# First version of a fused four-batch post-norm attention and mixture-of-experts block in raw Bass, with hand-written semaphores, float32r hi/lo matmuls and hardware loops on all five engines

A Trainium2 kernel in raw Bass, reviewed for correctness before it was run.

## The reference

~~~python
import numpy as np
import jax
import jax.numpy as jnp
def _softmax(x, axis=-1):
    return jax.nn.softmax(x, axis=axis)
def _gelu(x):
    return jax.nn.gelu(x, approximate=True)
def _silu(x):
    return jax.nn.silu(x)
def _sigmoid(x):
    return jax.nn.sigmoid(x)
def _layernorm(x, axis=-1, eps=1e-05):
    m = jnp.mean(x, axis=axis, keepdims=True)
    v = jnp.var(x, axis=axis, keepdims=True)
    return (x - m) / jnp.sqrt(v + eps)
def _scatter_add(tgt, idx, src, axis=0):
    return tgt.at[idx].add(src)
def _segment_sum(src, seg, n):
    return jax.ops.segment_sum(src, seg, n)
kernel_name = 'mk_seq_postln_d1_jaxref_r8_6acab3'
def setup_inputs(seed: int=0):
    np.random.seed(seed)
    _w = jnp.asarray
    def _L0_attn_setup():
        import jax, jax.numpy as jnp
        import numpy as np
        import math
        D_MODEL = 128
        EMB = 128
        key = jax.random.key(seed)
        ks = jax.random.split(key, 9)
        s = 1.0 / math.sqrt(EMB)
        x = jax.random.normal(ks[0], (4, 256, EMB), dtype=jnp.float32)
        W1 = jax.random.uniform(ks[1], (EMB, EMB), minval=-s, maxval=s)
        b1 = jax.random.uniform(ks[2], (EMB,), minval=-s, maxval=s)
        W2 = jax.random.uniform(ks[3], (EMB, EMB), minval=-s, maxval=s)
        b2 = jax.random.uniform(ks[4], (EMB,), minval=-s, maxval=s)
        W3 = jax.random.uniform(ks[5], (EMB, EMB), minval=-s, maxval=s)
        b3 = jax.random.uniform(ks[6], (EMB,), minval=-s, maxval=s)
        W4 = jax.random.uniform(ks[7], (EMB, EMB), minval=-s, maxval=s)
        b4 = jax.random.uniform(ks[8], (EMB,), minval=-s, maxval=s)
        return {'x': x, 'W1': W1, 'b1': b1, 'W2': W2, 'b2': b2, 'W3': W3, 'b3': b3, 'W4': W4, 'b4': b4}
    _L0_attn_in = _L0_attn_setup()
    def _L0_ffn_setup():
        import jax, jax.numpy as jnp
        import numpy as np
        B, S, H = (2, 256, 128)
        E, F, K = (64, 64, 8)
        G, TG = (8, 4)
        SCALE = 2.5
        F_SH = 64
        def _gate(x, gate_w, gate_bias):
            scores = jax.nn.sigmoid(x @ gate_w.T)
            sc = scores + gate_bias[None, :]
            T = x.shape[0]
            group_scores = jax.lax.top_k(sc.reshape(T, G, E // G), 2)[0].sum(-1)
            _, gidx = jax.lax.top_k(group_scores, TG)
            gmask = jnp.zeros((T, G), sc.dtype).at[jnp.arange(T)[:, None], gidx].set(1.0)
            smask = jnp.repeat(gmask, E // G, axis=1)
            masked = jnp.where(smask > 0, sc, -jnp.inf)
            _, tidx = jax.lax.top_k(masked, K)
            tw = jnp.take_along_axis(scores, tidx, axis=1)
            tw = tw / (tw.sum(-1, keepdims=True) + 1e-20)
            return (tidx, tw * SCALE)
        key = jax.random.key(seed)
        ks = jax.random.split(key, 9)
        def w(k, shape, fan_in):
            return jax.random.normal(k, shape, jnp.float32) / np.float32(np.sqrt(fan_in))
        return {'hidden_states': jax.random.normal(ks[0], (B, S, H), jnp.float32), 'gate_w': w(ks[1], (E, H), H), 'gate_bias': jax.random.normal(ks[2], (E,), jnp.float32) * 0.01, 'We_gate': w(ks[3], (E, H, F), H), 'We_up': w(ks[4], (E, H, F), H), 'We_down': w(ks[5], (E, F, H), F), 'Ws_gate': w(ks[6], (H, F_SH), H), 'Ws_up': w(ks[7], (H, F_SH), H), 'Ws_down': w(ks[8], (F_SH, H), F_SH)}
    _L0_ffn_in = _L0_ffn_setup()
    _d = {'L0_attn_x': _L0_attn_in['x'], 'L0_attn_W1': _L0_attn_in['W1'], 'L0_attn_b1': _L0_attn_in['b1'], 'L0_attn_W2': _L0_attn_in['W2'], 'L0_attn_b2': _L0_attn_in['b2'], 'L0_attn_W3': _L0_attn_in['W3'], 'L0_attn_b3': _L0_attn_in['b3'], 'L0_attn_W4': _L0_attn_in['W4'], 'L0_attn_b4': _L0_attn_in['b4'], 'L0_ffn_gate_w': _L0_ffn_in['gate_w'], 'L0_ffn_gate_bias': _L0_ffn_in['gate_bias'], 'L0_ffn_We_gate': _L0_ffn_in['We_gate'], 'L0_ffn_We_up': _L0_ffn_in['We_up'], 'L0_ffn_We_down': _L0_ffn_in['We_down'], 'L0_ffn_Ws_gate': _L0_ffn_in['Ws_gate'], 'L0_ffn_Ws_up': _L0_ffn_in['Ws_up'], 'L0_ffn_Ws_down': _L0_ffn_in['Ws_down']}
    _x0 = _d['L0_attn_x']
    _d['L0_attn_x'] = jax.random.normal(jax.random.fold_in(jax.random.key(seed), 1), (4, 1024, 128), dtype=_x0.dtype)
    del _x0
    return _d
def reference(L0_attn_x, L0_attn_W1, L0_attn_b1, L0_attn_W2, L0_attn_b2, L0_attn_W3, L0_attn_b3, L0_attn_W4, L0_attn_b4, L0_ffn_gate_w, L0_ffn_gate_bias, L0_ffn_We_gate, L0_ffn_We_up, L0_ffn_We_down, L0_ffn_Ws_gate, L0_ffn_Ws_up, L0_ffn_Ws_down):
    def _L0_attn_ref(x, W1, b1, W2, b2, W3, b3, W4, b4):
        import jax, jax.numpy as jnp
        import numpy as np
        import math
        D_MODEL = 128
        EMB = 128
        Q = x @ W1 + b1
        K = x @ W2 + b2
        V = x @ W3 + b3
        scale = 1.0 / math.sqrt(D_MODEL)
        scores = jnp.einsum('bse,bte->bst', Q, K) * scale
        attn = jax.nn.softmax(scores, axis=-1)
        out = jnp.einsum('bst,bte->bse', attn, V)
        return out @ W4 + b4
    def _L0_ffn_ref(hidden_states, gate_w, gate_bias, We_gate, We_up, We_down, Ws_gate, Ws_up, Ws_down):
        import jax, jax.numpy as jnp
        import numpy as np
        B, S, H = (2, 256, 128)
        E, F, K = (64, 64, 8)
        G, TG = (8, 4)
        SCALE = 2.5
        F_SH = 64
        def _gate(x, gate_w, gate_bias):
            scores = jax.nn.sigmoid(x @ gate_w.T)
            sc = scores + gate_bias[None, :]
            T = x.shape[0]
            group_scores = jax.lax.top_k(sc.reshape(T, G, E // G), 2)[0].sum(-1)
            _, gidx = jax.lax.top_k(group_scores, TG)
            gmask = jnp.zeros((T, G), sc.dtype).at[jnp.arange(T)[:, None], gidx].set(1.0)
            smask = jnp.repeat(gmask, E // G, axis=1)
            masked = jnp.where(smask > 0, sc, -jnp.inf)
            _, tidx = jax.lax.top_k(masked, K)
            tw = jnp.take_along_axis(scores, tidx, axis=1)
            tw = tw / (tw.sum(-1, keepdims=True) + 1e-20)
            return (tidx, tw * SCALE)
        b, s, h = hidden_states.shape
        x = hidden_states.reshape(-1, h).astype(jnp.float32)
        tidx, tw = _gate(x, gate_w, gate_bias)
        T = x.shape[0]
        w_dense = jnp.zeros((T, E), tw.dtype).at[jnp.arange(T)[:, None], tidx].add(tw)
        def body(acc, ws):
            wg, wu, wdn, cw = ws
            hmid = jax.nn.silu(x @ wg) * (x @ wu)
            return (acc + cw[:, None] * (hmid @ wdn), None)
        y, _ = jax.lax.scan(body, jnp.zeros_like(x), (We_gate, We_up, We_down, w_dense.T))
        y = y.reshape(b, s, h)
        shared = jax.nn.silu(hidden_states @ Ws_gate) * (hidden_states @ Ws_up) @ Ws_down
        return y + shared
    x = L0_attn_x
    x = _layernorm(x + _L0_attn_ref(x, L0_attn_W1, L0_attn_b1, L0_attn_W2, L0_attn_b2, L0_attn_W3, L0_attn_b3, L0_attn_W4, L0_attn_b4), axis=-1)
    x = _layernorm(x + _L0_ffn_ref(x, L0_ffn_gate_w, L0_ffn_gate_bias, L0_ffn_We_gate, L0_ffn_We_up, L0_ffn_We_down, L0_ffn_Ws_gate, L0_ffn_Ws_up, L0_ffn_Ws_down), axis=-1)
    return x
_drawn_inputs = setup_inputs
def setup_inputs(seed=0):
    import zlib
    import numpy as np
    out = dict(_drawn_inputs(seed))
    spreads = {}
    factors = {'L0_attn_b1': 4.085, 'L0_attn_b2': 8.0}
    for name, (base, spread) in spreads.items():
        noise = np.random.default_rng([zlib.crc32(name.encode()), seed]).standard_normal(out[name].shape)
        drawn = base * np.exp(spread * noise) if base else spread * noise
        out[name] = jnp.asarray(drawn.astype(out[name].dtype))
    for name, factor in factors.items():
        out[name] = (out[name] * factor).astype(out[name].dtype)
    return out
~~~

## The kernel

A first version; none has passed the check yet.

The kernel runs the whole layer on one core: attention, residual layernorm, grouped top-8 routing, 64 experts in pairs plus the shared expert, and a second layernorm. Each engine loops over the batches with its own instruction stream, and cumulative semaphores with batch-indexed thresholds order all work. Large matmuls use float32r operands split into high and low parts, so three fast passes give nearly fp32 accuracy. Expert weights and spread routing weights stream through four-slot rings while PSUM banks 6 and 7 hold the residual seed and the running expert sum.

~~~python
from contextlib import ExitStack
import concourse.bass as bass
from concourse import mybir
F32 = mybir.dt.float32
F32R = mybir.dt.float32r
ALU = mybir.AluOpType
ACT = mybir.ActivationFunctionType
AX = mybir.AxisListType
P = 128
HALF = 512
EPS = 1e-5
ROUTE_SCALE = 2.5
TOP_GROUPS = 4
FAR = 1e30
GONE = -3e38
UNROLL = 4
def block_kernel(nc, x, w_qkvo, b_qkvo, gate_wT, gate_bias, w_pairs, ident_in, lower_in, w_scratch, out):
    B, S, D = x.shape
    E = gate_wT.shape[1]
    F = P // 2
    GROUPS = 8
    NT = S // P
    NH = S // HALF
    TPH = HALF // P
    PAIRS = E // 2
    QP = PAIRS + 1
    STEPS = QP * NH
    SCALE = float(D) ** -0.5
    assert D == P and NH == 2 and E == 64 and w_pairs.shape[0] == QP and PAIRS % UNROLL == 0
    ctx = ExitStack()
    with ctx:
        def sb(name, shape, dt=F32):
            return ctx.enter_context(nc.sbuf_tensor(name, shape, dt))
        ident = sb("ident", [P, P])
        identr = sb("identr", [P, P], F32R)
        lower = sb("lower", [P, GROUPS, GROUPS])
        wq, wk, wv, wo = (sb(n, [P, P]) for n in ("wq", "wk", "wv", "wo"))
        wq_s = sb("wq_s", [P, P])
        bq_s = sb("bq_s", [P, 1])
        bias_cols = sb("bias_cols", [P, 4])
        bo_row = sb("bo_row", [P, P])
        bv_spread = sb("bv_spread", [P, P])
        b_row = sb("b_row", [P, P])
        gwT = sb("gwT", [P, E])
        gbias = sb("gbias", [P, E])
        minus_half = sb("minus_half", [P, TPH])
        x_tok = sb("x_tok", [P, NT, D])
        xT = sb("xT", [P, S])
        qT_hi, qT_lo, kT_hi, kT_lo = (sb(n, [P, S], F32R) for n in ("qT_hi", "qT_lo", "kT_hi", "kT_lo"))
        v_hi = sb("v_hi", [P, NT, D], F32R)
        v_lo = sb("v_lo", [P, NT, D], F32R)
        neg_max = sb("neg_max", [P, NT])
        row_sum = sb("row_sum", [P, NT])
        inv_sum = sb("inv_sum", [P, NT])
        probs = sb("probs", [P, 2, S])
        pT_hi = sb("pT_hi", [P, NT, HALF], F32R)
        pT_lo = sb("pT_lo", [P, NT, HALF], F32R)
        oT = sb("oT", [P, HALF])
        x_b = sb("x_b", [P, NT, D])
        x_res = sb("x_res", [P, NT, D])
        x1 = sb("x1", [P, NT, D])
        bn = sb("bn", [P, NT, 6])
        mv = sb("mv", [P, NT, 2])
        var_eps = sb("var_eps", [P, NT])
        rstd = sb("rstd", [P, NT])
        x1T = sb("x1T", [P, S])
        x1T_hi = sb("x1T_hi", [P, S], F32R)
        x1T_lo = sb("x1T_lo", [P, S], F32R)
        exp_neg = sb("exp_neg", [P, NT, E])
        denom = sb("denom", [P, E])
        sig = sb("sig", [P, E])
        biased = sb("biased", [P, GROUPS, E // GROUPS])
        hi4, lo4 = sb("hi4", [P, GROUPS, 4]), sb("lo4", [P, GROUPS, 4])
        hi2, lo2, mn2, mx2 = (sb(n, [P, GROUPS, 2]) for n in ("hi2", "lo2", "mn2", "mx2"))
        hi1, lo1, mn1, mx1 = (sb(n, [P, GROUPS, 1]) for n in ("hi1", "lo1", "mn1", "mx1"))
        g_score = sb("g_score", [P, GROUPS])
        beats = sb("beats", [P, GROUPS, GROUPS])
        ties = sb("ties", [P, GROUPS, GROUPS])
        ties_low = sb("ties_low", [P, GROUPS, GROUPS])
        beaten = sb("beaten", [P, GROUPS, GROUPS])
        rank = sb("rank", [P, GROUPS])
        g_in = sb("g_in", [P, GROUPS])
        g_out = sb("g_out", [P, GROUPS])
        kept = sb("kept", [P, GROUPS, E // GROUPS])
        masked = sb("masked", [P, GROUPS, E // GROUPS])
        top8 = sb("top8", [P, 8])
        replaced = sb("replaced", [P, E])
        chosen = sb("chosen", [P, E])
        w_raw8 = sb("w_raw8", [P, E])
        w_sum = sb("w_sum", [P, 1])
        w_den = sb("w_den", [P, 1])
        w_inv = sb("w_inv", [P, 1])
        w_tok = sb("w_tok", [P, NT, E])
        wT = sb("wT", [E, S])
        w_raw = sb("w_raw", [P, UNROLL, 3 * P])
        gu_hi = sb("gu_hi", [P, 2, 2 * P], F32R)
        gu_lo = sb("gu_lo", [P, 2, 2 * P], F32R)
        dn_hi = sb("dn_hi", [P, 2, P], F32R)
        dn_lo = sb("dn_lo", [P, 2, P], F32R)
        w_spread = sb("w_spread", [P, UNROLL, S])
        act_g = sb("act_g", [P, 2, HALF])
        gated = sb("gated", [P, 2, HALF])
        hid = sb("hid", [P, 2, HALF])
        hid_hi = sb("hid_hi", [P, 2, HALF], F32R)
        hid_lo = sb("hid_lo", [P, 2, HALF], F32R)
        yT = sb("yT", [P, NH, HALF])
        bn2 = sb("bn2", [P, NT, 6])
        mv2 = sb("mv2", [P, NT, 2])
        var_eps2 = sb("var_eps2", [P, NT])
        rstd2 = sb("rstd2", [P, NT])
        y_out = sb("y_out", [P, NT, D])
        ps = ctx.enter_context(nc.psum_tensor("ps", [P, 8, HALF], F32))
        SCORES = (0, 2)
        TURN = (4, 5)
        PV, PROJ = 6, 7
        GATE, UP, SUM = (0, 1), (2, 3), (6, 7)
        PER, FIRST, sem = {}, {}, {}
        def signal(name, per, first=0):
            PER[name], FIRST[name] = per, first
            sem[name] = ctx.enter_context(nc.semaphore(name))
        for name in ("const_in", "const_dve", "brow_ps", "brow_sb"):
            signal(name, 0)
        signal("x_in", 16)
        for name, per in dict(
            xT_ps=2, xT_a=1, xT_d=1, q_ps=2, k_ps=2, v_ps=2, q_hi=2, k_hi=2, v_hi_sb=2, q_lo=2, k_lo=2, v_lo_sb=2, xb_sb=1,
            score_ps=NT, max_sb=NT, probs_sb=NT, pT_ps=2 * NT, pT_hi_sb=2 * NT, pT_lo_sb=2 * NT,
            pv_ps=NH, oT_sb=NH, proj_ps=NH, inv_sb=NH, res_sb=NT, bn_sb=NT, mv_sb=NT, ve_sb=NH, rstd_sb=NH, x1_sb=NT,
            x1T_ps=2, x1T_sb=2, x1T_hi_sb=2, x1T_lo_sb=2, logit_ps=1, exp_sb=1, w_ready=NT, wT_ps=2, wT_sb=2,
            gu_hi_sb=QP, gu_lo_sb=QP, dn_hi_sb=QP, dn_lo_sb=QP, gu_ps=STEPS, silu_sb=STEPS, m1_sb=STEPS, m2_sb=STEPS,
            hid_hi_sb=STEPS, hid_lo_sb=STEPS, dn_ps=STEPS,
            yT_sb=NH, yt_ps=NH, bn2_sb=NT, mv2_sb=NT, ve2_sb=NH, rstd2_sb=NH,
        ).items():
            signal(name, per)
        signal("y_sb", NT, first=1)
        signal("held", 0)
        signal("wT_out", 16)
        for k in range(UNROLL):
            signal(f"w_in{k}", 16 * (PAIRS // UNROLL) + 16 * (k == 0))
            signal(f"spread_in{k}", 32 * (PAIRS // UNROLL))
        signal("out_done", 16 * NH)
        DVE_ROUTE = 30
        signal("route", DVE_ROUTE * NT)
        def upto(name, b, k):
            return sem[name], b * PER[name] + k + FIRST[name]
        def cols(bank, t):
            return ps[:, bank, t * P:(t + 1) * P]
        def tile(m, t):
            return m[:, t * P:(t + 1) * P]
        def half(m, h):
            return m[:, h * HALF:(h + 1) * HALF]
        def split3(to, lhs, rhs, start=True, stop=True):
            nc.tensor.matmul(to, lhs[0], rhs[0], start=start, stop=False)
            nc.tensor.matmul(to, lhs[0], rhs[1], start=False, stop=False)
            return nc.tensor.matmul(to, lhs[1], rhs[0], start=False, stop=stop)
        def hold(engine):
            engine.sem_inc(sem["held"], 1)
        block = ctx.enter_context(nc.Block())
        N_CONST = 10
        @block.sync
        def _(sp):
            for dst, src in ((ident, ident_in), (wq, w_qkvo[0]), (wk, w_qkvo[1]), (wv, w_qkvo[2]), (wo, w_qkvo[3]), (gwT, gate_wT)):
                sp.dma_start(dst[:, :], src).then_inc(sem["const_in"], 16)
            with nc.allow_non_contiguous_dma(reason="four short bias columns"):
                sp.dma_start(bias_cols[:, :], b_qkvo.rearrange("n d -> d n")).then_inc(sem["const_in"], 16)
            sp.dma_start(lower[:, :, :].rearrange("p a b -> p (a b)"), lower_in.to_broadcast([P, GROUPS * GROUPS])).then_inc(sem["const_in"], 16)
            sp.dma_start(gbias[:, :], gate_bias.to_broadcast([P, E])).then_inc(sem["const_in"], 16)
            sp.dma_start(bo_row[:, :], b_qkvo[3:4, :].to_broadcast([P, D])).then_inc(sem["const_in"], 16)
            def load_pair(b, q, slot):
                sp.dma_start(w_raw[:, slot, :], w_pairs[q, :, :]).then_inc(sem[f"w_in{slot}"], 16)
            def load_spread(b, q, slot):
                for k in range(2):
                    row = w_scratch[b, 2 * q - 2 + k, :].rearrange("(o s) -> o s", o=1)
                    sp.dma_start(w_spread[k * F:(k + 1) * F, slot, :], row.to_broadcast([F, S])).then_inc(sem[f"spread_in{slot}"], 16)
            with sp.Fori(0, B) as b:
                sp.wait_ge(*upto("y_sb", b, 0))
                for q in range(UNROLL):
                    load_pair(b, q, q)
                sp.wait_ge(*upto("wT_out", b, 16))
                for q in range(1, UNROLL):
                    load_spread(b, q, q)
                with sp.Fori(0, PAIRS // UNROLL - 1) as i:
                    for k in range(UNROLL):
                        q = UNROLL * i + UNROLL + k
                        sp.wait_ge(*upto("dn_hi_sb", b, q - UNROLL + 1))
                        sp.wait_ge(*upto("dn_lo_sb", b, q - UNROLL + 1))
                        load_pair(b, q, k)
                        sp.wait_ge(*upto("m2_sb", b, NH * (q - UNROLL + 1)))
                        load_spread(b, q, k)
                q = PAIRS
                sp.wait_ge(*upto("dn_hi_sb", b, q - UNROLL + 1))
                sp.wait_ge(*upto("dn_lo_sb", b, q - UNROLL + 1))
                load_pair(b, q, 0)
                sp.wait_ge(*upto("m2_sb", b, NH * (q - UNROLL + 1)))
                load_spread(b, q, 0)
        @block.tensor
        def _(pe):
            pe.wait_ge(sem["const_in"], 16 * N_CONST)
            pe.wait_ge(sem["const_dve"], 4)
            nc.tensor.matmul(cols(PROJ, 0), bv_spread[:, :], wo[:, :], start=True, stop=True).then_inc(sem["brow_ps"], 1)
            def attention(b):
                pe.wait_ge(*upto("x_in", b, 16))
                pe.wait_ge(*upto("y_sb", b, 0))
                for h in range(NH):
                    for t in range(TPH):
                        mm = nc.tensor.transpose(cols(TURN[h], t), x_tok[:, TPH * h + t, :], ident[:, :])
                    mm.then_inc(sem["xT_ps"], 1)
                for h in range(NH):
                    pe.wait_ge(*upto(("xT_a", "xT_d")[h], b, 1))
                    nc.tensor.matmul(ps[:, SCORES[0] + h, :], wq_s[:, :], half(xT, h), start=True, stop=True).then_inc(sem["q_ps"], 1)
                    nc.tensor.matmul(ps[:, SCORES[1] + h, :], wk[:, :], half(xT, h), start=True, stop=True).then_inc(sem["k_ps"], 1)
                for h in range(NH):
                    for t in range(TPH):
                        mm = nc.tensor.matmul(cols(TURN[h], t), tile(xT, TPH * h + t), wv[:, :], start=True, stop=True)
                    mm.then_inc(sem["v_ps"], 1)
                def scores(j):
                    if j == 0:
                        for n in ("q_hi", "q_lo", "k_hi", "k_lo"):
                            pe.wait_ge(*upto(n, b, 2))
                    if j >= 2:
                        pe.wait_ge(*upto("probs_sb", b, j - 1))
                    for h in range(NH):
                        mm = split3(ps[:, SCORES[j % 2] + h, :], (tile(qT_hi, j), tile(qT_lo, j)), (half(kT_hi, h), half(kT_lo, h)))
                    mm.then_inc(sem["score_ps"], 1)
                def turn_probs(j):
                    pe.wait_ge(*upto("probs_sb", b, j + 1))
                    for h in range(NH):
                        if j == 0:
                            pe.wait_ge(*upto("v_lo_sb", b, h + 1))
                        else:
                            pe.wait_ge(*upto("pT_lo_sb", b, 2 * j - 1 + h))
                        for t in range(TPH):
                            mm = nc.tensor.transpose(cols(TURN[h], t), probs[:, j % 2, (TPH * h + t) * P:(TPH * h + t + 1) * P], ident[:, :])
                        mm.then_inc(sem["pT_ps"], 1)
                def mix(h):
                    pe.wait_ge(*upto("pT_lo_sb", b, 2 * TPH * (h + 1)))
                    if h:
                        pe.wait_ge(*upto("oT_sb", b, h))
                    for t in range(NT):
                        mm = split3(ps[:, PV, :], (v_hi[:, t, :], v_lo[:, t, :]), (pT_hi[:, t, :], pT_lo[:, t, :]), start=(t == 0), stop=(t == NT - 1))
                    mm.then_inc(sem["pv_ps"], 1)
                def project(h):
                    pe.wait_ge(*upto("oT_sb", b, h + 1))
                    if h:
                        pe.wait_ge(*upto("res_sb", b, TPH * h))
                    for t in range(TPH):
                        mm = nc.tensor.matmul(cols(PROJ, t), tile(oT, t), wo[:, :], start=True, stop=True)
                    mm.then_inc(sem["proj_ps"], 1)
                scores(0)
                scores(1)
                for j in range(NT):
                    turn_probs(j)
                    if j + 2 < NT:
                        scores(j + 2)
                    if j == TPH - 1:
                        mix(0)
                    if j == TPH:
                        project(0)
                mix(1)
                project(1)
            def turn_x1(b):
                for h in range(NH):
                    pe.wait_ge(*upto("x1_sb", b, TPH * (h + 1)))
                    for t in range(TPH):
                        mm = nc.tensor.transpose(cols(TURN[h], t), x1[:, TPH * h + t, :], ident[:, :])
                    mm.then_inc(sem["x1T_ps"], 1)
                for h in range(NH):
                    pe.wait_ge(*upto("x1T_sb", b, h + 1))
                    for t in range(TPH):
                        k = TPH * h + t
                        mm = nc.tensor.matmul(ps[:, PROJ, k * E:(k + 1) * E], tile(x1T, k), gwT[:, :], start=True, stop=True)
                mm.then_inc(sem["logit_ps"], 1)
            def turn_weights(b):
                for h in range(NH):
                    pe.wait_ge(*upto("w_ready", b, TPH * (h + 1)))
                    pe.wait_ge(*upto("x1T_lo_sb", b, h + 1))
                    hold(pe)
                    for t in range(TPH):
                        mm = nc.tensor.transpose(ps[0:E, TURN[h], t * P:(t + 1) * P], w_tok[:, TPH * h + t, :], ident[:, :])
                    mm.then_inc(sem["wT_ps"], 1)
            def experts(b):
                def seed(c):
                    pe.wait_ge(*upto("x1T_hi_sb", b, c + 1))
                    pe.wait_ge(*upto("x1T_lo_sb", b, c + 1))
                    nc.tensor.matmul(ps[:, SUM[c], :], identr[:, :], half(x1T_hi, c), start=True, stop=False)
                    nc.tensor.matmul(ps[:, SUM[c], :], identr[:, :], half(x1T_lo, c), start=False, stop=False)
                def gate_up(q, slot, c):
                    if c == 0:
                        pe.wait_ge(*upto("gu_hi_sb", b, q + 1))
                        pe.wait_ge(*upto("gu_lo_sb", b, q + 1))
                    if not (isinstance(q, int) and q == 0):
                        pe.wait_ge(*upto("silu_sb", b, NH * q + c - 1))
                        pe.wait_ge(*upto("m1_sb", b, NH * q + c - 1))
                    rhs = (half(x1T_hi, c), half(x1T_lo, c))
                    split3(ps[:, GATE[c], :], (gu_hi[:, slot, 0:P], gu_lo[:, slot, 0:P]), rhs)
                    split3(ps[:, UP[c], :], (gu_hi[:, slot, P:2 * P], gu_lo[:, slot, P:2 * P]), rhs).then_inc(sem["gu_ps"], 1)
                def down(q, slot, c, stop=False):
                    if c == 0:
                        pe.wait_ge(*upto("dn_hi_sb", b, q + 1))
                        pe.wait_ge(*upto("dn_lo_sb", b, q + 1))
                    pe.wait_ge(*upto("hid_lo_sb", b, NH * q + c + 1))
                    split3(ps[:, SUM[c], :], (dn_hi[:, slot, :], dn_lo[:, slot, :]), (hid_hi[:, c, :], hid_lo[:, c, :]),
                           start=False, stop=stop).then_inc(sem["dn_ps"], 1)
                pe.wait_ge(*upto("exp_sb", b, 1))
                for c in range(NH):
                    seed(c)
                for c in range(NH):
                    gate_up(0, 0, c)
                with pe.Fori(0, PAIRS // UNROLL) as i:
                    for k in range(UNROLL):
                        q = UNROLL * i + 1 + k
                        for c in range(NH):
                            gate_up(q, (k + 1) % 2, c)
                        for c in range(NH):
                            down(q - 1, k % 2, c)
                for c in range(NH):
                    down(PAIRS, PAIRS % 2, c, stop=True)
                for c in range(NH):
                    pe.wait_ge(*upto("yT_sb", b, c + 1))
                    for t in range(TPH):
                        mm = nc.tensor.transpose(cols(TURN[c], t), yT[:, c, t * P:(t + 1) * P], ident[:, :])
                    mm.then_inc(sem["yt_ps"], 1)
            with pe.Fori(0, B) as b:
                attention(b)
                turn_x1(b)
                turn_weights(b)
                experts(b)
        @block.scalar
        def _(act):
            act.wait_ge(sem["const_in"], 16 * N_CONST)
            act.wait_ge(sem["const_dve"], 4)
            def copy(to, of):
                return nc.scalar.activation(to, of, ACT.Copy)
            def attention(b):
                act.wait_ge(*upto("xT_ps", b, 1))
                copy(half(xT, 0), ps[:, TURN[0], :]).then_inc(sem["xT_a"], 1)
                for h in range(NH):
                    act.wait_ge(*upto("q_ps", b, h + 1))
                    nc.scalar.activation(half(qT_hi, h), ps[:, SCORES[0] + h, :], ACT.Identity, bias=bq_s[:, 0:1]).then_inc(sem["q_hi"], 1)
                    act.wait_ge(*upto("k_ps", b, h + 1))
                    nc.scalar.activation(half(kT_hi, h), ps[:, SCORES[1] + h, :], ACT.Identity, bias=bias_cols[:, 1:2]).then_inc(sem["k_hi"], 1)
                for h in range(NH):
                    act.wait_ge(*upto("v_ps", b, h + 1))
                    copy(v_hi[:, TPH * h:TPH * (h + 1), :].rearrange("p t d -> p (t d)"), ps[:, TURN[h], :]).then_inc(sem["v_hi_sb"], 1)
                def exps(j):
                    act.wait_ge(*upto("max_sb", b, j + 1))
                    if j >= 2:
                        act.wait_ge(*upto("pT_ps", b, 2 * (j - 1)))
                    nc.scalar.activation(probs[:, j % 2, :], ps[:, SCORES[j % 2]:SCORES[j % 2] + 2, :].rearrange("p a b -> p (a b)"),
                                         ACT.Exp, bias=neg_max[:, j:j + 1], accum_out=row_sum[:, j:j + 1]).then_inc(sem["probs_sb"], 1)
                def probs_hi(j):
                    for h in range(NH):
                        act.wait_ge(*upto("pT_ps", b, 2 * j + h + 1))
                        if j == TPH:
                            act.wait_ge(*upto("pv_ps", b, 1))
                        copy(pT_hi[:, TPH * h:TPH * (h + 1), (j % TPH) * P:(j % TPH + 1) * P],
                             ps[:, TURN[h], :].rearrange("p (t d) -> p t d", d=P)).then_inc(sem["pT_hi_sb"], 1)
                def out_turned(h):
                    act.wait_ge(*upto("pv_ps", b, h + 1))
                    if h:
                        act.wait_ge(*upto("proj_ps", b, h))
                    copy(oT[:, :], ps[:, PV, :]).then_inc(sem["oT_sb"], 1)
                exps(0)
                for j in range(NT):
                    if j + 1 < NT:
                        exps(j + 1)
                    if j == TPH:
                        out_turned(0)
                    probs_hi(j)
                out_turned(1)
            def turned_x1(b):
                for h in range(NH):
                    act.wait_ge(*upto("x1T_ps", b, h + 1))
                    copy(half(x1T, h), ps[:, TURN[h], :]).then_inc(sem["x1T_sb"], 1)
                    copy(half(x1T_hi, h), ps[:, TURN[h], :]).then_inc(sem["x1T_hi_sb"], 1)
                act.wait_ge(*upto("logit_ps", b, 1))
                nc.scalar.activation(exp_neg[:, :, :].rearrange("p t e -> p (t e)"), ps[:, PROJ, :], ACT.Exp, scale=-1.0).then_inc(sem["exp_sb"], 1)
            def turned_weights(b):
                for h in range(NH):
                    act.wait_ge(*upto("wT_ps", b, h + 1))
                    copy(half(wT, h), ps[0:E, TURN[h], :]).then_inc(sem["wT_sb"], 1)
            def experts(b):
                def gu_split(q, raw, slot, loads):
                    act.wait_ge(sem[f"w_in{raw}"], b * PER[f"w_in{raw}"] + 16 * loads)
                    if not is_first_two(q):
                        act.wait_ge(*upto("gu_ps", b, NH * (q - 1)))
                    copy(gu_hi[:, slot, :], w_raw[:, raw, 0:2 * P]).then_inc(sem["gu_hi_sb"], 1)
                def dn_split(q, raw, slot):
                    if not is_first_two(q):
                        act.wait_ge(*upto("dn_ps", b, NH * (q - 1)))
                    copy(dn_hi[:, slot, :], w_raw[:, raw, 2 * P:3 * P]).then_inc(sem["dn_hi_sb"], 1)
                def silu(q, c):
                    act.wait_ge(*upto("gu_ps", b, NH * q + c + 1))
                    if not is_shared(q):
                        act.wait_ge(*upto("m1_sb", b, NH * q + c - 1))
                    nc.scalar.activation(act_g[:, c, :], ps[:, GATE[c], :], ACT.Silu).then_inc(sem["silu_sb"], 1)
                act.wait_ge(*upto("y_sb", b, 0))
                gu_split(0, 0, 0, 1)
                dn_split(0, 0, 0)
                silu(0, 0)
                silu(0, 1)
                gu_split(1, 1, 1, 1)
                def body(i, last=False):
                    for k in range(UNROLL):
                        q = UNROLL * i + 1 + k
                        if not (last and k == UNROLL - 1):
                            gu_split(q + 1, (k + 2) % UNROLL, k % 2, i + (1 if k + 2 < UNROLL else 2))
                        dn_split(q, (k + 1) % UNROLL, (k + 1) % 2)
                        silu(q, 0)
                        silu(q, 1)
                with act.Fori(0, PAIRS // UNROLL - 1) as i:
                    body(i)
                body(PAIRS // UNROLL - 1, last=True)
                for c in range(NH):
                    act.wait_ge(*upto("dn_ps", b, STEPS - 1 + c))
                    copy(yT[:, c, :], ps[:, SUM[c], :]).then_inc(sem["yT_sb"], 1)
            with act.Fori(0, B) as b:
                attention(b)
                turned_x1(b)
                turned_weights(b)
                experts(b)
        @block.gpsimd
        def _(gp):
            gp.wait_ge(sem["brow_sb"], 1)
            def power(to, of):
                return nc.gpsimd.tensor_tensor(to, of, minus_half[:, :], ALU.pow)
            def subtract(to, a, hi):
                return nc.gpsimd.tensor_tensor(to, a, hi.bitcast(F32), ALU.subtract)
            def experts(b):
                def gu_split(q, raw, slot):
                    gp.wait_ge(*upto("gu_hi_sb", b, q + 1))
                    subtract(gu_lo[:, slot, :], w_raw[:, raw, 0:2 * P], gu_hi[:, slot, :]).then_inc(sem["gu_lo_sb"], 1)
                def dn_split(q, raw, slot):
                    gp.wait_ge(*upto("dn_hi_sb", b, q + 1))
                    subtract(dn_lo[:, slot, :], w_raw[:, raw, 2 * P:3 * P], dn_hi[:, slot, :]).then_inc(sem["dn_lo_sb"], 1)
                def hid_split(q, c):
                    gp.wait_ge(*upto("hid_hi_sb", b, NH * q + c + 1))
                    subtract(hid_lo[:, c, :], hid[:, c, :], hid_hi[:, c, :]).then_inc(sem["hid_lo_sb"], 1)
                gu_split(0, 0, 0)
                dn_split(0, 0, 0)
                hid_split(0, 0)
                gu_split(1, 1, 1)
                hid_split(0, 1)
                def body(i, last=False):
                    for k in range(UNROLL):
                        q = UNROLL * i + 1 + k
                        if not (last and k == UNROLL - 1):
                            gu_split(q + 1, (k + 2) % UNROLL, k % 2)
                        dn_split(q, (k + 1) % UNROLL, (k + 1) % 2)
                        hid_split(q, 0)
                        hid_split(q, 1)
                with gp.Fori(0, PAIRS // UNROLL - 1) as i:
                    body(i)
                body(PAIRS // UNROLL - 1, last=True)
            with gp.Fori(0, B) as b:
                gp.wait_ge(*upto("y_sb", b, 0))
                hold(gp)
                gp.dma_start(x_tok[:, :, :], x[b, :, :].rearrange("(t p) d -> p t d", p=P)).then_inc(sem["x_in"], 16)
                gp.wait_ge(*upto("x_in", b, 16))
                nc.gpsimd.tensor_tensor(x_b[:, :, :], x_tok[:, :, :], b_row[:, :].unsqueeze(1).to_broadcast([P, NT, D]), ALU.add).then_inc(sem["xb_sb"], 1)
                for h in range(NH):
                    gp.wait_ge(*upto("ve_sb", b, h + 1))
                    power(rstd[:, TPH * h:TPH * (h + 1)], var_eps[:, TPH * h:TPH * (h + 1)]).then_inc(sem["rstd_sb"], 1)
                gp.wait_ge(*upto("wT_sb", b, 2))
                hold(gp)
                gp.dma_start(w_scratch[b, :, :], wT[:, :]).then_inc(sem["wT_out"], 16)
                experts(b)
                for h in range(NH):
                    gp.wait_ge(*upto("ve2_sb", b, h + 1))
                    power(rstd2[:, TPH * h:TPH * (h + 1)], var_eps2[:, TPH * h:TPH * (h + 1)]).then_inc(sem["rstd2_sb"], 1)
                for h in range(NH):
                    gp.wait_ge(*upto("y_sb", b, TPH * (h + 1)))
                    hold(gp)
                    gp.dma_start(out[b, h * HALF:(h + 1) * HALF, :].rearrange("(t p) d -> p t d", p=P),
                                 y_out[:, TPH * h:TPH * (h + 1), :]).then_inc(sem["out_done"], 16)
            gp.wait_ge(sem["out_done"], 16 * B * NH)
        @block.vector
        def _(ve):
            nc.vector.memset(minus_half[:, :], -0.5).then_inc(sem["y_sb"], 1)
            ve.wait_ge(sem["const_in"], 16 * N_CONST)
            nc.vector.tensor_copy(bv_spread[:, :], bias_cols[:, 2:3].to_broadcast([P, P])).then_inc(sem["const_dve"], 1)
            nc.vector.tensor_copy(identr[:, :], ident[:, :]).then_inc(sem["const_dve"], 1)
            nc.vector.tensor_scalar(wq_s[:, :], wq[:, :], SCALE, None, ALU.mult).then_inc(sem["const_dve"], 1)
            nc.vector.tensor_scalar(bq_s[:, :], bias_cols[:, 0:1], SCALE, None, ALU.mult).then_inc(sem["const_dve"], 1)
            ve.wait_ge(sem["brow_ps"], 1)
            nc.vector.tensor_tensor(b_row[:, :], cols(PROJ, 0), bo_row[:, :], ALU.add).then_inc(sem["brow_sb"], 1)
            def rest(to, of, bias, hi):
                return nc.vector.scalar_tensor_tensor(out=to, in0=of, scalar=bias, in1=hi.bitcast(F32), op0=ALU.add, op1=ALU.subtract)
            def attention(b):
                ve.wait_ge(*upto("xT_ps", b, 2))
                nc.vector.tensor_copy(half(xT, 1), ps[:, TURN[1], :]).then_inc(sem["xT_d"], 1)
                for h in range(NH):
                    ve.wait_ge(*upto("q_hi", b, h + 1))
                    rest(half(qT_lo, h), ps[:, SCORES[0] + h, :], bq_s[:, 0:1], half(qT_hi, h)).then_inc(sem["q_lo"], 1)
                    ve.wait_ge(*upto("k_hi", b, h + 1))
                    rest(half(kT_lo, h), ps[:, SCORES[1] + h, :], bias_cols[:, 1:2], half(kT_hi, h)).then_inc(sem["k_lo"], 1)
                for h in range(NH):
                    ve.wait_ge(*upto("v_hi_sb", b, h + 1))
                    nc.vector.tensor_tensor(v_lo[:, TPH * h:TPH * (h + 1), :].rearrange("p t d -> p (t d)"), ps[:, TURN[h], :],
                                            v_hi[:, TPH * h:TPH * (h + 1), :].rearrange("p t d -> p (t d)").bitcast(F32),
                                            ALU.subtract).then_inc(sem["v_lo_sb"], 1)
                def row_max(j):
                    ve.wait_ge(*upto("score_ps", b, j + 1))
                    nc.vector.tensor_reduce(neg_max[:, j:j + 1], ps[:, SCORES[j % 2]:SCORES[j % 2] + 2, :].rearrange("p a b -> p (a b)"),
                                            AX.X, ALU.max, negate=True).then_inc(sem["max_sb"], 1)
                def probs_lo(j):
                    at = slice((j % TPH) * P, (j % TPH + 1) * P)
                    for h in range(NH):
                        ve.wait_ge(*upto("pT_hi_sb", b, 2 * j + h + 1))
                        nc.vector.tensor_tensor(pT_lo[:, TPH * h:TPH * (h + 1), at], ps[:, TURN[h], :].rearrange("p (t d) -> p t d", d=P),
                                                pT_hi[:, TPH * h:TPH * (h + 1), at].bitcast(F32), ALU.subtract).then_inc(sem["pT_lo_sb"], 1)
                def residual_norm(h):
                    tiles = range(TPH * h, TPH * (h + 1))
                    quad = slice(TPH * h, TPH * (h + 1))
                    ve.wait_ge(*upto("probs_sb", b, TPH * (h + 1)))
                    nc.vector.reciprocal(inv_sum[:, quad], row_sum[:, quad]).then_inc(sem["inv_sb"], 1)
                    ve.wait_ge(*upto("inv_sb", b, h + 1))
                    ve.wait_ge(*upto("proj_ps", b, h + 1))
                    ve.wait_ge(*upto("xb_sb", b, 1))
                    for j in tiles:
                        nc.vector.scalar_tensor_tensor(out=x_res[:, j, :], in0=cols(PROJ, j % TPH), scalar=inv_sum[:, j:j + 1],
                                                       in1=x_b[:, j, :], op0=ALU.mult, op1=ALU.add).then_inc(sem["res_sb"], 1)
                    for j in tiles:
                        ve.wait_ge(*upto("res_sb", b, j + 1))
                        nc.vector.bn_stats(bn[:, j, :], x_res[:, j, :]).then_inc(sem["bn_sb"], 1)
                    for j in tiles:
                        ve.wait_ge(*upto("bn_sb", b, j + 1))
                        hold(ve)
                        nc.vector.bn_aggr(mv[:, j, :], bn[:, j, :]).then_inc(sem["mv_sb"], 1)
                    ve.wait_ge(*upto("mv_sb", b, TPH * (h + 1)))
                    nc.vector.tensor_scalar(var_eps[:, quad], mv[:, quad, 1], EPS, None, ALU.add).then_inc(sem["ve_sb"], 1)
                def normalise(h):
                    ve.wait_ge(*upto("rstd_sb", b, h + 1))
                    for j in range(TPH * h, TPH * (h + 1)):
                        nc.vector.tensor_scalar(x1[:, j, :], x_res[:, j, :], mv[:, j, 0:1], rstd[:, j:j + 1],
                                                ALU.subtract, ALU.mult).then_inc(sem["x1_sb"], 1)
                row_max(0)
                for j in range(NT):
                    if j + 1 < NT:
                        row_max(j + 1)
                    probs_lo(j)
                    if j == TPH + 1:
                        residual_norm(0)
                    if j == TPH + 2:
                        normalise(0)
                residual_norm(1)
                normalise(1)
            def turned_x1(b):
                for h in range(NH):
                    ve.wait_ge(*upto("x1T_hi_sb", b, h + 1))
                    nc.vector.tensor_tensor(half(x1T_lo, h), ps[:, TURN[h], :], half(x1T_hi, h).bitcast(F32), ALU.subtract).then_inc(sem["x1T_lo_sb"], 1)
            def route(b, j):
                links = 0
                def link(instruction):
                    nonlocal links
                    instruction.then_inc(sem["route"], 1)
                    links += 1
                    ve.wait_ge(*upto("route", b, j * DVE_ROUTE + links))
                v = nc.vector
                link(v.tensor_scalar(denom[:, :], exp_neg[:, j, :], 1.0, None, ALU.add))
                link(v.reciprocal(sig[:, :], denom[:, :]))
                link(v.tensor_tensor(biased[:, :, :].rearrange("p g e -> p (g e)"), sig[:, :], gbias[:, :], ALU.add))
                link(v.tensor_tensor(hi4[:, :, :], biased[:, :, 0:4], biased[:, :, 4:8], ALU.max))
                link(v.tensor_tensor(lo4[:, :, :], biased[:, :, 0:4], biased[:, :, 4:8], ALU.min))
                for hi_a, lo_a, hi_b, lo_b, mn, mx, w in ((hi4, lo4, hi2, lo2, mn2, mx2, 2), (hi2, lo2, hi1, lo1, mn1, mx1, 1)):
                    link(v.tensor_tensor(hi_b[:, :, :], hi_a[:, :, 0:w], hi_a[:, :, w:2 * w], ALU.max))
                    link(v.tensor_tensor(mn[:, :, :], hi_a[:, :, 0:w], hi_a[:, :, w:2 * w], ALU.min))
                    link(v.tensor_tensor(mx[:, :, :], lo_a[:, :, 0:w], lo_a[:, :, w:2 * w], ALU.max))
                    link(v.tensor_tensor(lo_b[:, :, :], mn[:, :, :], mx[:, :, :], ALU.max))
                link(v.tensor_tensor(g_score[:, :], hi1[:, :, 0], lo1[:, :, 0], ALU.add))
                other = g_score[:, :].unsqueeze(1).to_broadcast([P, GROUPS, GROUPS])
                own = g_score[:, :].unsqueeze(2).to_broadcast([P, GROUPS, GROUPS])
                link(v.tensor_tensor(beats[:, :, :], other, own, ALU.is_gt))
                link(v.tensor_tensor(ties[:, :, :], other, own, ALU.is_equal))
                link(v.tensor_tensor(ties_low[:, :, :], ties[:, :, :], lower[:, :, :], ALU.mult))
                link(v.tensor_tensor(beaten[:, :, :], beats[:, :, :], ties_low[:, :, :], ALU.add))
                link(v.tensor_reduce(rank[:, :], beaten[:, :, :], AX.X, ALU.add))
                link(v.tensor_scalar(g_in[:, :], rank[:, :], TOP_GROUPS - 0.5, None, ALU.is_lt))
                link(v.tensor_scalar(g_out[:, :], g_in[:, :], FAR, -FAR, ALU.mult, ALU.add))
                link(v.tensor_tensor(kept[:, :, :], biased[:, :, :], g_in[:, :].unsqueeze(2).to_broadcast([P, GROUPS, E // GROUPS]), ALU.mult))
                link(v.tensor_tensor(masked[:, :, :], kept[:, :, :], g_out[:, :].unsqueeze(2).to_broadcast([P, GROUPS, E // GROUPS]), ALU.add))
                flat = masked[:, :, :].rearrange("p g e -> p (g e)")
                hold(ve)
                link(v.max(top8[:, :], flat))
                hold(ve)
                link(v.match_replace(out=replaced[:, :], in_to_replace=top8[:, :], in_values=flat, imm_value=GONE))
                link(v.tensor_tensor(chosen[:, :], replaced[:, :], flat, ALU.not_equal))
                link(v.tensor_tensor(w_raw8[:, :], sig[:, :], chosen[:, :], ALU.mult))
                link(v.tensor_reduce(w_sum[:, :], w_raw8[:, :], AX.X, ALU.add))
                link(v.tensor_scalar(w_den[:, :], w_sum[:, :], 1e-20, None, ALU.add))
                link(v.reciprocal(w_inv[:, :], w_den[:, :]))
                v.tensor_scalar(w_tok[:, j, :], w_raw8[:, :], w_inv[:, 0:1], ROUTE_SCALE, ALU.mult, ALU.mult).then_inc(sem["w_ready"], 1)
                assert links == DVE_ROUTE
            def experts(b):
                def hidden(q, c, spread=None, loads=None):
                    n = NH * q + c
                    ve.wait_ge(*upto("silu_sb", b, n + 1))
                    if not is_shared(q):
                        ve.wait_ge(*upto("m2_sb", b, n - 1))
                    nc.vector.tensor_tensor(gated[:, c, :], act_g[:, c, :], ps[:, UP[c], :], ALU.mult).then_inc(sem["m1_sb"], 1)
                    ve.wait_ge(*upto("m1_sb", b, n + 1))
                    if not is_shared(q):
                        ve.wait_ge(*upto("hid_lo_sb", b, n - 1))
                        ve.wait_ge(sem[f"spread_in{spread}"], b * PER[f"spread_in{spread}"] + 32 * loads)
                        m2 = nc.vector.tensor_tensor(hid[:, c, :], gated[:, c, :], half(w_spread[:, spread, :], c), ALU.mult)
                    else:
                        m2 = nc.vector.tensor_copy(hid[:, c, :], gated[:, c, :])
                    m2.then_inc(sem["m2_sb"], 1)
                    ve.wait_ge(*upto("m2_sb", b, n + 1))
                    if not is_shared(q):
                        ve.wait_ge(*upto("dn_ps", b, n - 1))
                    nc.vector.tensor_copy(hid_hi[:, c, :], hid[:, c, :]).then_inc(sem["hid_hi_sb"], 1)
                hidden(0, 0)
                hidden(0, 1)
                with ve.Fori(0, PAIRS // UNROLL) as i:
                    for k in range(UNROLL):
                        for c in range(NH):
                            hidden(UNROLL * i + 1 + k, c, (k + 1) % UNROLL, i + 1)
                for h in range(NH):
                    quad = slice(TPH * h, TPH * (h + 1))
                    ve.wait_ge(*upto("yt_ps", b, h + 1))
                    for t in range(TPH):
                        nc.vector.bn_stats(bn2[:, TPH * h + t, :], cols(TURN[h], t)).then_inc(sem["bn2_sb"], 1)
                    for t in range(TPH):
                        j = TPH * h + t
                        ve.wait_ge(*upto("bn2_sb", b, j + 1))
                        hold(ve)
                        nc.vector.bn_aggr(mv2[:, j, :], bn2[:, j, :]).then_inc(sem["mv2_sb"], 1)
                    ve.wait_ge(*upto("mv2_sb", b, TPH * (h + 1)))
                    nc.vector.tensor_scalar(var_eps2[:, quad], mv2[:, quad, 1], EPS, None, ALU.add).then_inc(sem["ve2_sb"], 1)
                for h in range(NH):
                    ve.wait_ge(*upto("rstd2_sb", b, h + 1))
                    for t in range(TPH):
                        j = TPH * h + t
                        nc.vector.tensor_scalar(y_out[:, j, :], cols(TURN[h], t), mv2[:, j, 0:1], rstd2[:, j:j + 1],
                                                ALU.subtract, ALU.mult).then_inc(sem["y_sb"], 1)
            with ve.Fori(0, B) as b:
                attention(b)
                turned_x1(b)
                ve.wait_ge(*upto("exp_sb", b, 1))
                hold(ve)
                with ve.Fori(0, NT) as j:
                    route(b, j)
                experts(b)
def is_shared(q):
    return isinstance(q, int) and q == 0
def is_first_two(q):
    return isinstance(q, int) and q < 2
def kernel(**inputs):
    import numpy as np
    import concourse.bacc as bacc
    from concourse.bass_utils import run_bass_kernel_spmd
    a = {k: np.asarray(v) for k, v in inputs.items()}
    x = np.ascontiguousarray(a["L0_attn_x"])
    B, S, D = x.shape
    E, _, F = a["L0_ffn_We_gate"].shape
    def pairs(routed, shared, axis):
        all_ = np.concatenate([shared[None], np.zeros_like(shared)[None], routed])
        return np.concatenate([all_[0::2], all_[1::2]], axis=axis)
    w_pairs = np.concatenate([
        pairs(a["L0_ffn_We_gate"], a["L0_ffn_Ws_gate"], 2),
        pairs(a["L0_ffn_We_up"], a["L0_ffn_Ws_up"], 2),
        pairs(a["L0_ffn_We_down"], a["L0_ffn_Ws_down"], 1),
    ], axis=2)
    arrays = {
        "x": x,
        "w_qkvo": np.stack([a[f"L0_attn_W{i}"] for i in (1, 2, 3, 4)]),
        "b_qkvo": np.stack([a[f"L0_attn_b{i}"] for i in (1, 2, 3, 4)]),
        "gate_wT": np.ascontiguousarray(a["L0_ffn_gate_w"].T),
        "gate_bias": a["L0_ffn_gate_bias"][None],
        "w_pairs": np.ascontiguousarray(w_pairs),
        "ident_in": np.eye(P, dtype=np.float32),
        "lower_in": np.tril(np.ones((8, 8), np.float32), -1).reshape(1, -1),
    }
    nc = bacc.Bacc("TRN2", target_bir_lowering=False, num_devices=1)
    args = [nc.dram_tensor(n, v.shape, mybir.dt.from_np(v.dtype), kind="ExternalInput").ap() for n, v in arrays.items()]
    args.append(nc.dram_tensor("w_scratch", (B, E, S), F32, kind="Internal").ap())
    args.append(nc.dram_tensor("out", x.shape, F32, kind="ExternalOutput").ap())
    block_kernel(nc, *args)
    r = run_bass_kernel_spmd(nc, [arrays], core_ids=[0])
    return r.results[0]["out"]
~~~

## The check

The check is the build for the chip, then a run in the instruction-level simulator with its race detector on. The run must end, and the outputs must be finite and agree with the reference within bounds. The ways it can end:

A. it passes
B. a data race: two accesses to the same memory (SBUF, PSUM or DRAM) that nothing orders, a PSUM bank conflict among them
C. a semaphore race: a wait that different increments can meet, or an increment or clear that is not ordered with a wait and can change what the wait sees
D. deadlock or hang: instructions wait on each other for ever, whether the build finds the cycle, the simulator stops, or the run times out
E. NaN or inf turns up in an output or on the way
F. wrong values: finite, but they differ from the reference by more than the check allows
G. a read of memory that was never written or still holds another tile's data, or an access out of bounds
H. the build refuses the kernel: no space, an operand or instruction that the hardware rules do not allow, or a check of the builder such as low-precision accumulation
I. the chip stops the program with an error

## The review, before the run

**Space.** The SBUF tensors come to about 172 KiB per partition, and `ps` takes exactly the eight PSUM banks. There are about 73 semaphores, and the largest count is `route` at 30·8·4 = 960. All of this fits.

**Weight ring.** Slot 0 receives q = 0, 4, …, 32, which is 9 loads and matches `16 * (k == 0)`. The other slots receive 8. For `gu_split(q + 1, …)`, k = 2 reads slot 0 for q' = 4i+4, load i+2, as coded. A reload waits for `dn_hi_sb` and `dn_lo_sb` at q−3, so pair q−4 is finished. Safe.

**Spread ring.** Each slot gets 8 loads of 32. DVE waits for 32·(i+1), and a reload waits `m2_sb` ≥ 2(q−3). Only one load per slot is in flight, so no later DMA can fill an earlier count. Safe.

**Expert pipeline.** For step n = 2q+c:
- `act_g` waits m1 of n−2.
- `hid` waits hid_lo of n−2.
- `hid_hi` waits down of n−2.
- GATE and UP wait both silu and m1 of n−2.
- The final copies wait `dn_ps` 65 and 66, out of STEPS = 66.

The stream orders on PE, ACT, DVE and Pool for q = 0, 1, 2 form no cycle.

**PSUM banks.**
- Scores alternate banks 0–1 and 2–3 behind `probs_sb`.
- TURN[h] goes PE, ACT, DVE, then PE again behind `pT_lo_sb` 2j−1+h.
- `normalise(0)` runs before `probs_lo(7)`, but `mix(1)` waits `pT_lo_sb` 16 before `turn_x1` reuses TURN.
- Bank 7 passes from projection to logits to sum behind `x1_sb` and `exp_sb`.
- No group's start clears a bank that still accumulates.

**Same-engine dependencies.** Each DVE read-after-write has a wait. The routing chain has exactly 30 links. Pool reads results of other engines behind semaphores.

**Numerics.** The top-2 merge, tie rule, `match_replace` mask and pair layout (shared and zero first) match the reference. The V bias folded through W4 is valid because softmax rows sum to one. A near-tie routing flip remains a small risk.

**Build.** Pool `ALU.pow`, Pool writes of F32R and `ACT.Silu` cannot be closed from the text.

**Batch turnover.** The threshold `upto("y_sb", b, 0)` = 8b+1 acts as the batch barrier. It proves that the previous batch's compute is finished, which covers `x_tok`, `w_raw`, `gu_*` and `xT`. `wT` is covered because `wT_out` is waited on and feeds the spread loads.

**Least trusted: `y_out`.** It has one copy, `sb("y_out", [P, NT, D])`. At the end of batch b, Pool issues two DMAs that read it, `gp.dma_start(out[b, …], y_out[…]).then_inc(sem["out_done"], 16)`. In batch b+1, DVE overwrites the same bytes in `nc.vector.tensor_scalar(y_out[:, j, :], …)`, after waiting only on `rstd2_sb`.

`y_sb` proves that `y_out` was written, not that the store has read it. The only wait on `out_done` is `gp.wait_ge(sem["out_done"], 16 * B * NH)`, after the loop. No semaphore therefore carries a store's completion to the next write directly. DVE needs something like `out_done` ≥ 32·b before the first `y_out` write.

One indirect argument remains. The next x load goes out on the same Pool queue, and `x_in` is waited on before `xb_sb`. The Trainium skill's DMA page says that within one queue of one SDMA engine a later completion implies earlier descriptors have finished reading. It also says that sharing a queue does not replace waiting on the completion semaphore. A whole batch of compute lies between, so the values would probably be right. A detector that follows only semaphore edges would still report the pair in the second trip. A detector that treats the Pool queue as FIFO would accept it. Every other DMA here has an explicit completion edge.

Chances: A 36%, B 43%, C 2%, D 3%, E 1%, F 5%, G 1%, H 8%, I 1%.

Forecast: B.

## The result

The version passed the check.

## Why

The pass settles that the build took the kernel, the run ended, the race detector reported nothing and the outputs were within bounds. No run with a part left out is shown, so every slip below is reasoned and not run.

**`y_out` across batches.** Pool issues two stores that read `y_out`, and DVE rewrites it in the next batch. There is no direct wait on `out_done` inside the loop. There is still a path. The next load, `gp.dma_start(x_tok[:, :, :], …)`, follows the stores on the same Pool queue. Both sides of the stores and of the load have 128 partitions outermost, so by the Trainium skill's page "DMA: Bandwidth & Descriptors" each spreads over all 16 engines. That page also says that, within one queue of one engine, a later descriptor's completion means earlier ones have finished reading. The store only reads `y_out`, so finished reading is all DVE needs.

PE then waits with `pe.wait_ge(*upto("x_in", b, 16))`, and the next `y_out` write depends on that through PE's transposes. Loading `x` from the SP queue, or before the stores, would have removed this path. A second one would remain: the later `w_scratch` store on the Pool queue, whose 64 partitions also divide over 16 engines, and whose `wT_out` SP waits on before the spread loads that DVE needs. The result fits this path but does not show which edge the detector used.

**The batch barrier.** The `memset` of `minus_half` adds one to `y_sb`, and `FIRST` adds the same one to each threshold. `upto("y_sb", b, 0)` is 8b+1, which needs all eight tiles of every earlier batch. Without `first=1` the threshold would be met one tile early. PE could then write new transposes into the TURN banks while DVE still reads the last tile.

**Expert rings.** `gu_split(q)` waits for `gu_ps` at 2(q−1), so both halves of q−2 are done before that slot is rewritten. `gu_hi_sb` receives 2 increments before the loop, 28 in seven trips and 3 in the last body. The total is 33 = QP, so the per-batch base stays right. One increment too many or too few would put the `gu_hi_sb` thresholds of later batches out of step with the count.

**Pair and spread loads.** Within a batch, SP reloads a pair slot only after `dn_hi_sb` and `dn_lo_sb` reach q−3, and a spread slot only after `m2_sb` reaches 2(q−3). Each spread load adds 32 to its slot's semaphore, and the next load into that slot is issued only after the earlier one was used. A half-landed load therefore cannot be topped up by a later one.

**PSUM banks with two readers.** ACT reads TURN[h] first, and DVE waits for `pT_hi_sb`. For j ≥ 1, `turn_probs` rewrites the bank only after `pT_lo_sb` at 2j−1+h. Bank 7 passes from projection to logits behind `x1_sb`, and from logits to the expert sum behind `exp_sb`. PE's own `exp_sb` wait repeats an order that `w_ready` already carries: `turn_weights` waits for `w_ready` before `seed(1)` writes bank 7, and DVE waits for `exp_sb` before it routes.

**Attention halves.** `probs_hi` waits for `pv_ps` when `j == TPH`, so `mix(0)` has finished reading `pT_hi` and `pT_lo` before they are refilled.

**Routing numerics.** The logits use plain F32 matmuls. `g_out` is `g_in*FAR - FAR`, which is exactly 0 for a kept group, so its scores keep all their bits. Adding FAR to the scores themselves would lose those bits.

**Build.** The pass closes `ALU.pow` on Pool, Pool's F32R outputs and `ACT.Silu` for this build and simulator. The margin to the bounds and the reason for each `hold(...)`, whose semaphore no one waits on, are not settled.

## On a chip

The reuse of `y_out` rests on the DMA page's rule that earlier descriptors of one engine's queue have finished reading when a later one completes, and nothing shown tests it here on a chip. The skill's ScalarE page says that activations are table approximations with error budgets; nothing shown measures whether routing near ties and the final error differ on a chip.

## The review in hindsight

The forecast was B, and the version passed. The step that went wrong is the weight put on "A detector that follows only semaphore edges would still report the pair in the second trip." The sentence is conditional and may be right, but preferring it over the next one assumed how the detector orders DMAs, and nothing shown supports that.

The review had the right argument in hand: same Pool queue, `x_in` waited on, earlier descriptors finished reading. It then set against it the warning that a shared queue does not replace a wait. That warning concerns a DMA that reads what an earlier DMA wrote. The store only reads `y_out`, so the rule about finished reads is the one that applies.

The code, read with the DMA page's rule, spoke against a real overlap before any run, though not for how the detector counts it. Stores and load are all `gp.dma_start` in program order, all have 128 partitions outermost, and `x_in` stands ahead of the next batch's `y_out` write. "No semaphore therefore carries a store's completion to the next write" holds only of a direct wait: `x_in` carries the end of the reads.

The pass contradicts none of the other checks, among them the ring counts, the bank hand-overs and the 30 routing links. One count in the review was off: the largest semaphore count is that of the `spread_in` semaphores, 256·4 = 1024, not `route` at 960.

## What to carry to other kernels

When a buffer is rewritten after a DMA that read it, ask whether the rewrite needs the DMA's completion or only the end of its reads. By the DMA page's rule a later DMA on the same queue and the same engines, waited on by its semaphore, speaks for the second, but the page names the completion semaphore as the ordering a kernel author has. Check that both transfers spread over the same engines, and follow the wait as far as the rewriting engine. With batch-indexed thresholds, count the increments of a whole batch against the per-batch base, and carry any initial increment into every threshold.
